# A change to a kernel

A Trainium2 kernel in raw Bass. Each change is traced through the code before it is run; then its result is given, and at the end why.

## The inputs

From the reference program:

~~~python
kernel_name = 'mk_adj_resnorm_d1_adj_r2_b3974e'
_drawn_inputs = setup_inputs
def setup_inputs(seed: int=0):
    np.random.seed(seed)
    _w = jnp.asarray
    def _rec_inputs():
        import jax
        import jax.numpy as jnp
        _gk = jax.random.key(seed)
        x = -0.0002928 + 1 * jax.random.normal(jax.random.fold_in(_gk, 1), (2048, 512), jnp.float32)
        _w = (1.0 + jnp.arange(2048, dtype=jnp.float32)) ** (-0.5)
        _w = _w / _w.mean()
        _pij = jnp.clip(0.00195312 * _w[:, None] * _w[None, :], 0.0, 1.0)
        _a = jax.random.uniform(jax.random.fold_in(_gk, 2), (2048, 2048)) < _pij
        _af = _a.astype(jnp.float32)
        adj = _af
        return (x, adj)
    x, adj = _rec_inputs()
    def _L0_gnn_setup():
        import jax, jax.numpy as jnp
        import numpy as np
        N = 2048
        D_IN = 512
        H = 16
        DH = D_IN // H
        ALPHA = 0.2
        MASK_VAL = -65500.0
        key = jax.random.key(seed)
        ks = jax.random.split(key, 7)
        x = jax.random.normal(ks[0], (N, D_IN), dtype=jnp.float32)
        adj = jax.random.randint(ks[1], (N, N), 0, 2).astype(jnp.float32)
        s = 1.0 / np.sqrt(D_IN)
        W_seq = jax.random.normal(ks[2], (D_IN, D_IN), dtype=jnp.float32) * s
        a1 = jax.random.normal(ks[3], (DH,), dtype=jnp.float32) / np.sqrt(DH)
        a2 = jax.random.normal(ks[4], (DH,), dtype=jnp.float32) / np.sqrt(DH)
        W_out = jax.random.normal(ks[5], (D_IN, D_IN), dtype=jnp.float32) * s
        b_out = jax.random.normal(ks[6], (D_IN,), dtype=jnp.float32) * 0.01
        return {'x': x, 'adj': adj, 'W_seq': W_seq, 'a1': a1, 'a2': a2, 'W_out': W_out, 'b_out': b_out}
    _L0_gnn_all = _L0_gnn_setup()
    _L0_gnn_in = {k: v for k, v in _L0_gnn_all.items() if k in ('W_seq', 'a1', 'a2', 'W_out', 'b_out')}
    del _L0_gnn_all
    return {'x': x, 'adj': adj, 'L0_gnn_W_seq': _L0_gnn_in['W_seq'], 'L0_gnn_a1': _L0_gnn_in['a1'], 'L0_gnn_a2': _L0_gnn_in['a2'], 'L0_gnn_W_out': _L0_gnn_in['W_out'], 'L0_gnn_b_out': _L0_gnn_in['b_out']}
def setup_inputs(seed=0):
    import zlib
    import numpy as np
    out = dict(_drawn_inputs(seed))
    spreads = {}
    factors = {'L0_gnn_b_out': 7.183}
    for name, (base, spread) in spreads.items():
        noise = np.random.default_rng([zlib.crc32(name.encode()), seed]).standard_normal(out[name].shape)
        drawn = base * np.exp(spread * noise) if base else spread * noise
        out[name] = jnp.asarray(drawn.astype(out[name].dtype))
    for name, factor in factors.items():
        out[name] = (out[name] * factor).astype(out[name].dtype)
    return out
~~~

## The kernel

This version passes the check below. Parts that the changes do not touch are left out, as marked.

~~~python
from contextlib import ExitStack
import concourse.bass as bass
from concourse import mybir
F32 = mybir.dt.float32
F16 = mybir.dt.float16
U32 = mybir.dt.uint32
I8 = mybir.dt.int8
F8 = mybir.dt.float8e4
ALU = mybir.AluOpType
ACT = mybir.ActivationFunctionType
AX = mybir.AxisListType
P = 128
N, D, H, DH = 2048, 512, 16, 32
NT = N // P
# ... lines 15 to 17 left out
HW = DH + 1
# ... lines 19 to 24 left out
RING = NT
GRP = 4
GROUPS = H // GRP
ITB = 3
BANKS = -(-NT // ITB)
FULL = NT // ITB * ITB
# ... lines 31 to 42 stand in the diff
LOW_AT = ((6, 10, 14),) + ((9,),) * (H - 1)
BEHIND_AT = (None, range(2, NT)) + (range(6, NT),) * (H - 3) + ((5, 6, 8, 9),)
FINISH_AT = (11, 12, 13)
THREE_AT = (9, 11, 12)
# ... lines 47 to 50 left out
def dve_count(h, jt):
    return sum(len(DVE_TILES[k]) for k in range(h)) + sum(j in DVE_TILES[h] for j in range(jt + 1))
def act_count(h, jt):
    return NT * h + jt + 1 - dve_count(h, jt)
def gat_kernel(nc, x, adj, W_seq, a1, a2, W_out, b_out, out):
    with ExitStack() as ctx:
        def sb(name, shape, dt):
            return ctx.enter_context(nc.sbuf_tensor(name, shape, dt))
        def sem(name):
            return ctx.enter_context(nc.semaphore(name))
        adj8 = sb("adj8", [P, NT, N], I8)
        Vp = sb("Vp", [P, H, NT, 2, VW], F16)
        acc = sb("acc", [P, NT, H * HW], F32)
        abc = sb("abc", [P, 2, N], F32)
        tring = sb("tring", [P, RING, N], I8)
        low = sb("low", [P, NT, VW], F32)
        cab = sb("cab", [P, GRP, NT, VW], F32)
        ab = sb("ab", [P, NT, 2 * H], F32)
# ... lines 69 to 71 left out
        seq = acc[:].rearrange("p t (h c) -> p t h c", c=HW)
# ... lines 73 to 76 left out
        half = D // 2
        WC = half + H
        flat = Vp[:].rearrange("p h t s c -> p (h t s c)")
        HV = NT * 2 * VW
        stage = flat[:, 0:2 * STAGE * N].bitcast(F32).rearrange("p (r n) -> p r n", r=STAGE)
        pairs = flat[:, 8 * HV:8 * HV + TURNED * NT // 2 * P].rearrange("p (r q i) -> p r q i", r=TURNED, q=NT // 2)
        Wx = flat[:, 12 * HV:].bitcast(F32)[:, 0:2 * KT * WC].rearrange("p (k s c) -> p k s c", k=KT, s=2)
        early = flat[:, 14 * HV + 256:15 * HV].bitcast(F32)
        nbs = early[:, 0:NT * H].rearrange("p (t h) -> p t h", t=NT)
        misc = early[:, NT * H:]
        ones, mx, most, mcol = misc[:, 0:P], misc[:, 128:160], misc[:, 160:192], misc[:, 192:193]
# ... lines 88 to 100 stand in the diff
        Wo_sb = abc[:, 0, :].rearrange("p (k n) -> p k n", k=KT)
        free = flat.bitcast(F32)
        def pair(k):
            return free[:, 2 * k * D:2 * (k + 1) * D].rearrange("p (r n) -> p r n", r=2)
# ... lines 105 to 112 left out
        shift = free[:, 16 * D + 20:16 * D + 22]
        idl = free[:, 17 * D:17 * D + P]
        mhalf = free[:, 16 * D + 18:16 * D + 19]
# ... lines 116 to 122 stand in the diff
        a12_spread, a12_copied = sem("a12_spread"), sem("a12_copied")
        a_spread, block_set, block_ready = sem("a_spread"), sem("block_set"), sem("block_ready")
        w_turned, w_copied, wa_made, wa_copied = sem("w_turned"), sem("w_copied"), sem("wa_made"), sem("wa_copied")
        x_loaded = [sem(f"x_loaded{r}") for r in range(XS)]
        adj_loaded = [sem(f"adj_loaded{r}") for r in range(STAGE)]
        ident0, ident, ident_l = sem("ident0"), sem("ident"), sem("ident_l")
        wa_prod, wa_ready = [sem("wa_prod1"), sem("wa_prod2")], sem("wa_ready")
        x_turned, x_copied, seq_made, ab_copied, seq_copied = (
# ... lines 131 to 137 stand in the diff
            sem(s) for s in ("ones_set", "mx_part", "mx_ready", "mx_turned", "mcol_ready", "mx_spread", "Mb_ready"))
        e_in, e_out, r_sum, r_in, r_out = (sem(s) for s in ("e_in", "e_out", "r_sum", "r_in", "r_out"))
        vsc_step, scales_set, e_scaled = sem("vsc_step"), sem("scales_set"), sem("e_scaled")
        xp_made, high_made, v_ready = sem("xp_made"), sem("high_made"), sem("v_ready")
        abc_loaded = [sem("abc_loaded0"), sem("abc_loaded1")]
        above, u_ready, t_ready, t_free = sem("above"), sem("u_ready"), sem("t_ready"), sem("t_free")
        bank0_done, low_copied, joined = sem("bank0_done"), sem("low_copied"), sem("joined")
        adj_done, adj_copied, fin_step = sem("adj_done"), sem("adj_copied"), sem("fin_step")
        wo_loaded, bout_loaded = sem("wo_loaded"), sem("bout_loaded")
        xr_loaded = [sem("xr_loaded0"), sem("xr_loaded1")]
        stored = [sem("stored0"), sem("stored1")]
        den_inv, rden_ready, mhalf_set = sem("den_inv"), sem("rden_ready"), sem("mhalf_set")
        hid_ready, h_turned, h_copied, z_made = (sem(s) for s in ("hid_ready", "h_turned", "h_copied", "z_made"))
        shift_ready, out_last = sem("shift_ready"), sem("out_last")
        z_ready, zneg_ready, e_ready, elu_ready, y_ready = (sem(s) for s in ("z_ready", "zneg_ready", "e_ready", "elu_ready", "y_ready"))
        stats_ready, mv_ready, v_eps, rstd_ready, out_ready = (sem(s) for s in ("stats_ready", "mv_ready", "v_eps", "rstd_ready", "out_ready"))
# ... lines 154 to 159 left out
        def turned_pairs(it):
            return pairs[:, it % TURNED].bitcast(I8).rearrange("p q (i s) -> p q s i", s=2)
        def wa_bank(n):
            return bank[6 + n][:, 0:2 * H].rearrange("p (r h) -> p r h", r=2)
        def column_parts(i, q):
            if i < NT - 1:
                return ((slice(0, D), bank[q]),)
            return (slice(0, D // 2), bank[q][:, 0:D // 2]), (slice(D // 2, D), bank[2][:, 0:D // 2])
        def slot(jt):
# ... lines 169 to 174 stand in the diff
            else:
                wait_turned(eng, jt)
# ... lines 177 to 183 stand in the diff
            else:
                eng.wait_ge(abc_loaded[h % 2], 16 * ((h + 1) // 2))
        def load_a(eng, r, a):
            eng.dma_start(a_row[:, r, :].rearrange("p (q d) -> p q d", d=DH),
                          a.rearrange("(o q d) -> o q d", o=1, q=1).to_broadcast([1, P // DH, DH])).then_inc(a12_loaded, 16)
        def load_w(eng, k):
            eng.dma_start(Wx[:, k, :, 0:half], W_seq[k * P:(k + 1) * P, :].rearrange("p (s c) -> p s c", s=2)).then_inc(w_loaded[k], 16)
        @block.sync
        def _(sp):
            def load_x(t):
                if t >= XS:
                    sp.wait_ge(x_turned, t - XS + 1)
                sp.dma_start(xs[:, t % XS, :], x_t(t)).then_inc(x_loaded[t % XS], 16)
            def load_adj(t):
                if t >= STAGE:
                    sp.wait_ge(adj_cast, t - STAGE + 1)
                sp.dma_start(stage[:, t % STAGE, :], adj_n[t // 2, t % 2]).then_inc(adj_loaded[t % STAGE], 16)
            load_a(sp, 0, a1)
            load_x(0)
            for k in range(0, KT, 2):
                load_w(sp, k)
            for t in range(1, XS - 2):
                load_x(t)
# ... lines 207 to 221 stand in the diff
                sp.dma_start(scratch.rearrange("h (g t n) -> t h g n", g=4, t=4)[t],
                             aT[2 * H * t:2 * H * t + H, :].rearrange("p (g n) -> p g n", g=4)).then_inc(a_stored[t], 16)
            for t in range(4):
                sp.wait_ge(a_stored[t], 16)
            for h in range(1, H):
                if h == 1:
                    sp.wait_ge(seq_made, NT)
                if h >= 2:
                    sp.wait_ge(t_ready, NT * (h - 1))
                sp.dma_start(row(h), scratch[h:h + 1, :].partition_broadcast(P)).then_inc(abc_loaded[h % 2], 16)
            sp.wait_ge(t_ready, NT * (H - 1))
            sp.dma_start(Wo_sb, W_out.rearrange("(k p) n -> p k n", p=P)).then_inc(wo_loaded, 16)
            sp.wait_ge(t_free, NT * (H - 2))
            sp.dma_start(bout, b_out.rearrange("(o d) -> o d", o=1).partition_broadcast(P)).then_inc(bout_loaded, 16)
            for i in range(NT + 2):
                r = i % 2
                if i < NT:
                    if i >= 2:
                        sp.wait_ge(y_ready, i - 1)
                    sp.dma_start(xr[:, r, :], x_t(i)).then_inc(xr_loaded[r], 16)
                if i >= 2:
                    if i <= NT:
                        sp.wait_ge(out_ready, i - 1)
                    else:
                        sp.wait_ge(out_last, 1)
                    sp.dma_start(out_n[(i - 2) // 2, i % 2], ot[:, r, :]).then_inc(stored[r], 16)
            for q in range(2):
                sp.wait_ge(stored[q], 16 * NT // 2)
        @block.tensor
        def _(pe):
# ... lines 252 to 254 left out
            def turn_x(t):
                r = t % 2
                pe.wait_ge(x_loaded[t % XS], 16 * (t // XS + 1))
                if t >= 2:
                    pe.wait_ge(x_copied, t - 1)
                for k in range(KT):
                    mm = pe.transpose(bank[r][:, k * P:(k + 1) * P], xs[:, t % XS, k * P:(k + 1) * P], idf)
                mm.then_inc(x_turned, 1)
            def project(t, parts=(BY_VECTOR[0],) + BY_PE + (BY_VECTOR[1],)):
# ... lines 264 to 269 stand in the diff
                        pe.wait_ge(wa_copied, BY_PE.index(k) + 1)
                    elif t == 0:
                        pe.wait_ge(wa_ready, 2 * (BY_VECTOR.index(k) + 1))
                    for s in range(2):
                        mm = pe.matmul(bank[2 + 2 * r + s][:, 0:WC], xT[:, r, k * P:(k + 1) * P], Wx[:, k, s, :],
                                       start=(k == BY_VECTOR[0]), stop=(k == BY_VECTOR[1]))
                return mm
            def turn_w(n):
                k = BY_PE[n]
                pe.wait_ge(w_loaded[k], 16)
                for j in range(KT):
                    mm = pe.transpose(bank[6 + n][:, j * P:(j + 1) * P], Wx[:, k, j // 2, j % 2 * P:(j % 2 + 1) * P], idf)
                mm.then_inc(w_turned, 1)
            def w_times_a(n):
                pe.wait_ge(w_copied, n + 1)
                for j in range(KT):
# ... lines 286 to 291 stand in the diff
                        mm.then_inc(row0_spread, 1)
            pe.wait_ge(ones_set, 1)
            warm(14)
            pe.wait_ge(a12_loaded, 32)
            pe.matmul(bank[5][:, 0:2 * DH], ones[0:1, :], a_row[:, :, 0:DH], start=True, stop=True).then_inc(a12_spread, 1)
            for r in range(2):
                mm = pe.matmul(bank[4][:, 4 * r:4 * (r + 1)], a_row[:, r, :], ones[0:1, 0:4], start=True, stop=True)
# ... lines 299 to 301 left out
            turn_x(0)
# ... lines 303 to 306 left out
            w_times_a(0)
            w_times_a(1)
            warm(4)
# ... lines 310 to 332 stand in the diff
            pe.wait_ge(mx_ready, 1)
            pe.transpose(bank[6][0:2 * H, 0:P], mx, idf).then_inc(mx_turned, 1)
# ... lines 335 to 345 stand in the diff
                    b, c = it // ITB, it % ITB
                    mm = pe.matmul(bank[b][:, c * 2 * VW:(c + 1) * 2 * VW],
                                   slot(jt)[:, it * P:(it + 1) * P].bitcast(F8), Vp[:, h, jt, :, :],
                                   start=(jt == 0 and c == 0), stop=(jt == NT - 1), skip_group_check=True)
                return mm
            def adj_products(s):
                it, g = s % NT, s // NT
                pe.wait_ge(v_ready, GRP * (g + 1) + 1)
                if s == 0:
                    pe.wait_ge(Mb_ready, 1)
# ... lines 356 to 359 left out
                for jt in range(NT):
                    for part in range(2):
                        mm = pe.matmul(bank[6 + s % 2][:, 0:GRP * HW], adj8[:, jt, it * P:(it + 1) * P].bitcast(F8),
                                       Vp[:, GRP * g:GRP * (g + 1), jt, part, HW:VW],
                                       start=(jt == 0 and part == 0), stop=(jt == NT - 1 and part == 1))
                mm.then_inc(adj_done, 1)
            for h in range(H):
# ... lines 367 to 377 stand in the diff
                if h == H - 1:
                    for b in range(BANKS):
                        for jt in range(NT - LAST, NT):
                            if b == 0:
                                pe.wait_ge(t_ready, NT * h + jt + 1)
                            mm = mask_products(h, jt, range(b * ITB, min((b + 1) * ITB, NT)))
                        if b == 0:
                            mm.then_inc(bank0_done, 1)
                    mm.then_inc(t_free, LAST)
# ... lines 387 to 412 left out
        def _(act):
# ... lines 414 to 416 left out
            def copy_x(t):
                r = t % 2
                act.wait_ge(x_turned, t + 1)
                if t >= 2:
                    act.wait_ge(seq_made, t - 1)
                act.copy(xT[:, r, :], bank[r]).then_inc(x_copied, 1)
            def copy_w(n):
                act.wait_ge(w_turned, n + 1)
                act.copy(WT[:, n, :], bank[6 + n]).then_inc(w_copied, 1)
            def cast_adj(it):
                r = it % 2
                act.wait_ge(adj_loaded[it % STAGE], 16 * (it // STAGE + 1))
                if it >= 2:
# ... lines 430 to 438 stand in the diff
            def copy_wa(n):
                act.wait_ge(wa_made, n + 1)
                act.copy(Wx[:, BY_PE[n], :, half:WC], wa_bank(n)).then_inc(wa_copied, 1)
            copy_x(0)
            copy_w(0)
            copy_w(1)
# ... lines 445 to 476 stand in the diff
                    high = act.activation(Vp[:, k, tiles, 0, s * HW:(s + 1) * HW], xp[:, tiles, s, :], ACT.Copy, scale=1.0 / LO[s])
                high.then_inc(high_made, 1)
            def copy_adj_sums(s):
                it, g = s % NT, s // NT
                act.wait_ge(adj_done, s + 1)
                act.activation(acc[:, it, GRP * HW * g:GRP * HW * (g + 1)], bank[6 + s % 2][:, 0:GRP * HW],
# ... lines 483 to 485 left out
            def copy_low(tiles):
                for s in range(2):
# ... lines 488 to 490 left out
                    else:
                        into, made = low[:, FULL, s * HW:(s + 1) * HW], bank[BANKS - 1][:, VW + s * HW:VW + (s + 1) * HW]
                    copied = act.activation(into, made, ACT.Copy, scale=1.0 / LO[s])
                return copied
            for h in range(H):
                row_loaded(act, h)
# ... lines 497 to 510 stand in the diff
                    if h == 0 and jt == 5:
                        act.wait_ge(r_in, 1)
                        act.activation(ab[:, :, 0:H], ab[:, :, 0:H], ACT.Exp, scale=SLOPE - 1.0).then_inc(r_out, 1)
                    if h > 0 and jt < BEHIND_AT[h][0] and among:
                        copy_adj_sums(among.pop(0))
                    if h > 0 and jt == SUMS_AT[h]:
                        act.wait_ge(joined, h - 1)
                        act.wait_ge(t_free, NT * h)
                        copy_low(slice(0, FULL))
                        copy_low(slice(FULL, NT)).then_inc(low_copied, 1)
# ... lines 521 to 527 left out
            copy_low(slice(0, ITB)).then_inc(low_copied, 1)
            act.wait_ge(t_free, NT * H)
            copy_low(slice(ITB, FULL))
            copy_low(slice(FULL, NT)).then_inc(low_copied, 1)
            def turn_hidden(i):
# ... lines 533 to 535 left out
                act.copy(hT[:, i % 2, :], bank[6 + i % 2]).then_inc(h_copied, 1)
            turn_hidden(0)
            turn_hidden(1)
            for i in range(NT):
# ... lines 540 to 542 left out
                for n, (c, _) in enumerate(column_parts(i, r)):
                    act.wait_ge(z_ready, i + 1 + n)
                    act.activation(et[:, r, c], zt[:, r, c], ACT.Relu, scale=-1.0).then_inc(zneg_ready, 1)
                    act.wait_ge(zneg_ready, i + 1 + n)
                    act.activation(et[:, r, c], et[:, r, c], ACT.Exp, scale=-1.0).then_inc(e_ready, 1)
                if i + 2 < NT:
                    turn_hidden(i + 2)
                if i >= 1:
# ... lines 551 to 553 left out
                    act.activation(ot[:, q, :], yt[:, q, :], ACT.Identity, bias=shift[:, q:q + 1],
                                   scale=rstd[:, q:q + 1]).then_inc(out_ready, 1)
        @block.vector
        def _(dve):
            dve.memset(ones, 1.0).then_inc(ones_set, 1)
            dve.wait_ge(a12_spread, 1)
            dve.tensor_copy(a12[:, 0:DH], bank[5][:, 0:DH]).then_inc(a12_copied, 1)
            dve.tensor_scalar(a12[:, DH:2 * DH], bank[5][:, DH:2 * DH], -1.0, None, ALU.mult).then_inc(a12_copied, 1)
            dve.wait_ge(a_spread, 1)
            dve.wait_ge(block_set, 4)
            dve.tensor_tensor(a_block, bank[4][:, 0:8].rearrange("p (r h) -> p r h", r=2), own_rows, ALU.mult).then_inc(block_ready, 1)
            dve.wait_ge(a12_copied, 2)
            for n, k in enumerate(BY_VECTOR):
                dve.wait_ge(w_loaded[k], 16)
                dve.tensor_tensor(wtmp[0][:, k].rearrange("p (s h) d -> p s h d", s=2),
                                  Wx[:, k, :, 0:half].rearrange("p s (h d) -> p s h d", d=DH),
                                  a12[:, 0:DH].unsqueeze(1).unsqueeze(1).to_broadcast([P, 2, H // 2, DH]), ALU.mult).then_inc(wa_prod[0], 1)
                for r in range(2):
                    dve.wait_ge(wa_prod[r], n + 1)
                    dve.tensor_reduce(Wx[:, k, r, half:WC], wtmp[r][:, k], AX.X, ALU.add).then_inc(wa_ready, 1)
            def fix_adj(it):
                r, rows = it % 2, tring[:, it, :].bitcast(U32)
                dve.wait_ge(adj_cast, it + 1)
                dve.tensor_scalar(noedge[:, 4 * r:4 * r + 4], deg[:, r:r + 1].to_broadcast([P, 4]), 0.0, EDGE,
                                  ALU.is_equal, ALU.mult).then_inc(noedge_set, 1)
# ... lines 579 to 635 stand in the diff
            dve.tensor_scalar(vinv.bitcast(U32), vsc[:].bitcast(U32), EXPONENT, EXPONENT, ALU.bitwise_and, ALU.bitwise_xor).then_inc(vsc_step, 1)
            dve.tensor_scalar(vsc[:].bitcast(U32), vsc[:].bitcast(U32), EXPONENT, None, ALU.bitwise_and).then_inc(vsc_step, 1)
            dve.tensor_copy(Mb, Mps[:, 0:H]).then_inc(Mb_ready, 1)
            Mrow = Mb.unsqueeze(1).to_broadcast([P, NT, H])
            dve.wait_ge(vsc_step, 3)
            def scale_factors(n, heads):
                dve.wait_ge(e_out, 2 * n + 2)
                for s in range(2):
                    dve.scalar_tensor_tensor(out=Es[:, :, s, heads], in0=E[:, :, s, heads], scalar=LO[s] * TOP / 2,
                                             in1=vinv[:, heads].unsqueeze(1).to_broadcast([P, NT, heads.stop - heads.start]),
                                             op0=ALU.mult, op1=ALU.mult).then_inc(e_scaled, 1)
            scale_factors(0, slice(0, 1))
            dve.wait_ge(e_scaled, 2)
            dve.wait_ge(scales_set, 1)
            dve.wait_ge(seq_copied, NT)
            def values(k, tiles=slice(0, NT)):
                n = tiles.stop - tiles.start
                dve.tensor_tensor(xp[:, tiles], seq[:, tiles, k, :].unsqueeze(2).to_broadcast([P, n, 2, HW]),
                                  Es[:, tiles, :, k:k + 1].to_broadcast([P, n, 2, HW]), ALU.mult).then_inc(xp_made, 1)
            def split_low(k, tiles=slice(0, NT)):
                dve.wait_ge(high_made, k + 2 if k > 0 else 1 + PARTS.index(tiles))
                for s in range(2):
                    low = dve.scalar_tensor_tensor(out=Vp[:, k, tiles, 1, s * HW:(s + 1) * HW],
                                                   in0=Vp[:, k, tiles, 0, s * HW:(s + 1) * HW], scalar=-LO[s],
                                                   in1=xp[:, tiles, s, :], op0=ALU.mult, op1=ALU.add)
                low.then_inc(v_ready, 1)
# ... lines 662 to 669 left out
            def finish(step, first, n, done, tiles=slice(0, NT)):
# ... lines 671 to 680 left out
                if step == 2:
                    dve.wait_ge(fin_step, 3 * done + 2)
                    dve.tensor_tensor(acc_h, acc_h, part[0], ALU.add).then_inc(fin_step, 1)
            def inverse(n, tiles, heads):
                dve.reciprocal(rden[:, tiles, heads], seq[:, tiles, heads, DH]).then_inc(den_inv, 1)
                dve.wait_ge(den_inv, n + 1)
# ... lines 687 to 722 stand in the diff
                        dve.tensor_scalar(ab[:, :, 0:H], ab[:, :, 0:H], 0.0, None, ALU.max).then_inc(r_in, 1)
                    if h == H - 1 and jt == SUMS_AT[h]:
                        for step in range(3):
                            finish(step, h - GRP, 1, h - GRP)
                        dve.wait_ge(fin_step, 3 * (h - GRP + 1))
                        inverse(0, slice(0, NT), slice(0, H - GRP))
                    if h > 0 and jt == SUMS_AT[h]:
# ... lines 730 to 733 left out
                        join(h - 1, slice(FULL, NT)).then_inc(joined, 1)
# ... lines 735 to 737 left out
                    for k, at in zip(SPLITS[h], VALUES_AT[h]):
                        if jt == at:
                            dve.wait_ge(v_ready, k + 1)
# ... lines 741 to 745 left out
            def hidden(i):
                if i >= HID:
                    dve.wait_ge(h_turned, i - HID + 1)
                dve.tensor_tensor(hid[:, i % HID, :].rearrange("p (h d) -> p h d", h=H), seq[:, i, :, 0:DH],
                                  rden[:, i, :].unsqueeze(2).to_broadcast([P, H, DH]), ALU.mult).then_inc(hid_ready, 1)
            for part, tiles in enumerate((slice(0, ITB), slice(ITB, NT))):
# ... lines 752 to 755 left out
                else:
                    join(H - 1, slice(ITB, FULL))
                    join(H - 1, slice(FULL, NT)).then_inc(joined, 1)
# ... lines 759 to 768 left out
            def bias(i, c, made, n):
                dve.wait_ge(z_made, n)
                dve.tensor_tensor(zt[:, i % 2, c], made, bout[:, c], ALU.add).then_inc(z_ready, 1)
            def elu(i, c, n):
# ... lines 773 to 776 left out
                dve.scalar_tensor_tensor(out=yt[:, r, c], in0=zt[:, r, c], scalar=0.0, in1=et[:, r, c],
                                         op0=ALU.max, op1=ALU.add).then_inc(elu_ready, 1)
                dve.wait_ge(elu_ready, n)
                dve.wait_ge(xr_loaded[r], 16 * (i // 2 + 1))
                dve.scalar_tensor_tensor(out=yt[:, r, c], in0=yt[:, r, c], scalar=-1.0, in1=xr[:, r, c],
                                         op0=ALU.add, op1=ALU.add).then_inc(y_ready, 1)
# ... lines 783 to 813 left out
        def _(pool):
# ... lines 815 to 821 left out
            pool.affine_select(out=own_rows, in_=own_rows, compare_op=ALU.is_ge, fill=0.0, base=0,
                               pattern=[[0, 2], [-DH, 4]], channel_multiplier=1).then_inc(block_set, 1)
# ... lines 824 to 872 left out
~~~

## The check

Each version is built for the chip and then run in the instruction-level simulator with its race detector on. The run must end, and the outputs must be finite and agree with the reference within bounds. A version can fail by a data race, a semaphore race, a deadlock, NaN or inf, wrong values, a read of memory that it has not written, or a refusal by the build. The simulator fills memory that was never written with NaN and refuses most reads of bytes that still belong to an earlier tile.

## Change 1, to the kernel above

~~~diff
--- before.py
+++ after.py
@@ -31,12 +31,16 @@
 BY_PE, BY_VECTOR = (1, 3), (0, 2)
 XS, STAGE, TURNED = 6, 4, 4
 FIVE, SIX, SEVEN = (1, 4, 7, 10, 13), (1, 4, 6, 9, 11, 14), (1, 3, 6, 8, 10, 12, 14)
-DVE_TILES = (SIX, SIX, SEVEN, SEVEN, SIX, SIX, SIX, FIVE, SIX, SIX, SIX, FIVE, SIX, SEVEN, SEVEN, FIVE)
+DVE_TILES = ((1, 3, 4, 6, 7, 8), SIX, SEVEN, SEVEN, SIX, SIX, SIX, FIVE, SIX, SIX, SIX, FIVE, SIX, SEVEN, SEVEN, FIVE)
 MID, MID_AT = (0,) + (2,) * (H - 1), 7
 ROUNDS = (4, 4, 4, 4, 4, 4, 4, 4, 4, 4, 4, 4, 5, 5, 6, 0)
 SPLITS = ((1, 2, 3), (4,), (5,), (6,), (7,), (8,), (9,), (10,), (11,), (12,), (13,), (14,), (15,), (), (), ())
 PARTS = (slice(0, 4), slice(4, NT))
-SOON = 3 * N // 4
+EARLY = 9
+FIRST, SECOND, WHOLE = slice(0, N // 2), slice(N // 2, N), slice(0, N)
+DVE_EARLY = {10: (1,), 11: (3, 4), 12: (6,), 13: (7,), 14: (8,)}
+ACT_EARLY = {10: 0, 12: 2, 14: 5}
+AND_EARLY = {12: (0, 1), 13: (2,), 14: (3, 4), 15: (5, 6)}
 SUMS_AT = (None, 1) + (4,) * (H - 2)
 VALUES_AT = ((3, 7, 11),) + ((1,),) * (H - 1)
 HIGH_AT = ((5, 9, 13),) + ((6,),) * (H - 1)
@@ -88,13 +92,14 @@
         Mb, vinv = misc[:, 196:196 + H], misc[:, 228:228 + H]
         idf = misc[:, 372:372 + P]
         ones16 = ones.bitcast(F16)
-        E = tring[:, NT - 1, :].bitcast(F32).rearrange("p (t s h) -> p t s h", t=NT, s=2)
         mxc = misc[:, 244:244 + 8 * H].rearrange("p (c k) -> p c k", c=4)
         deg = flat[:, 15 * HV + P:15 * HV + P + 4].bitcast(F32)
         noedge = flat[:, 15 * HV + P + 4:15 * HV + P + 8].bitcast(I8)
         spare = cab[:].rearrange("p g t c -> p (g t c)")
         a_row = spare[0:1, 0:2 * P].rearrange("p (r c) -> p r c", r=2)
         a_block, own_rows = (spare[:, 2 * P + 8 * k:2 * P + 8 * (k + 1)].rearrange("p (r h) -> p r h", r=2) for k in range(2))
+        E = spare[:, 512:1024].rearrange("p (t s h) -> p t s h", t=NT, s=2)
+        row0 = spare[:, 2048:2048 + N]
         WT = spare[:, 1024:1024 + 2 * D].rearrange("p (k n) -> p k n", k=2)
         a12 = adj8[:, 0, 0:8 * DH].bitcast(F32)
         wtmp = [acc[:, (2 + r) * KT:(3 + r) * KT, 0:D].rearrange("p k (h d) -> p k h d", h=H) for r in range(2)]
@@ -116,7 +121,7 @@
         sums = ctx.enter_context(nc.psum_tensor("sums", [P, BANKS, 512], F32))
         bank = [sums[:, k, :] for k in range(BANKS)]
         bank += [ctx.enter_context(nc.psum_tensor(f"bank{k}", [P, 512], F32))[:] for k in range(BANKS, 8)]
-        row0_bank = (bank[0], bank[0], bank[1], bank[0])
+        row0_bank = (bank[6], bank[7], bank[6], bank[7])
         Mps = bank[6][:, 2 * P:2 * P + 2 * H]
         scratch = nc.dram_tensor("a_rows", [H, N], F32, kind="Internal")
         w_loaded, a12_loaded = [sem(f"w_loaded{k}") for k in range(KT)], sem("a12_loaded")
@@ -131,7 +136,8 @@
             sem(s) for s in ("x_turned", "x_copied", "seq_made", "ab_copied", "seq_copied"))
         adj_cast, noedge_set, adj_fixed = (sem(s) for s in ("adj_cast", "noedge_set", "adj_fixed"))
         adj_turned = [sem(f"adj_turned{r}") for r in range(TURNED)]
-        adj_ready = [sem("adj_ready0"), sem("adj_ready1")]
+        adj_ready, nbs_made = sem("adj_ready"), sem("nbs_made")
+        u_first, above_first, t_first = sem("u_first"), sem("above_first"), sem("t_first")
         a_turned, a_copied, row0_spread, row0_copied = (sem(s) for s in ("a_turned", "a_copied", "row0_spread", "row0_copied"))
         a_stored, most_ready = [sem(f"a_stored{t}") for t in range(4)], sem("most_ready")
         ones_set, mx_part, mx_ready, mx_turned, mcol_ready, mx_spread, Mb_ready = (
@@ -169,6 +175,8 @@
             return tring[:, jt, :]
         def wait_turned(eng, it):
             eng.wait_ge(adj_turned[it % TURNED], 16 * (it // TURNED + 1))
+        def mask_columns(h, jt):
+            return SECOND if h == 0 and jt < EARLY else WHOLE
         def slot_free(eng, h, jt):
             if h > 0:
                 eng.wait_ge(t_free, NT * (h - 1) + jt + 1)
@@ -177,7 +185,7 @@
         def projected(t, columns):
             return sums[:, 2 + 2 * (t % 2):4 + 2 * (t % 2), columns]
         def row(h):
-            return abc[:, h % 2, :]
+            return abc[:, h % 2, :] if h > 0 else row0
         def row_loaded(eng, h):
             if h == 0:
                 eng.wait_ge(row0_copied, 4)
@@ -207,15 +215,15 @@
             def turn_adj(it):
                 sp.wait_ge(adj_fixed, it + 1)
                 if it >= TURNED:
-                    sp.wait_ge(adj_ready[it % 2], (it - TURNED) // 2 + 1)
+                    sp.wait_ge(adj_ready, it - TURNED + 1)
                 sp.dma_start(pairs[:, it % TURNED], tring[:, it, :].bitcast(F16), transpose=True).then_inc(adj_turned[it % TURNED], 16)
             for t in range(NT):
                 load_adj(t)
-                if t >= STAGE - 1:
-                    turn_adj(t - STAGE + 1)
+                if t >= STAGE:
+                    turn_adj(t - STAGE)
                 if t + XS - 2 < NT:
                     load_x(t + XS - 2)
-            for t in range(NT - STAGE + 1, NT):
+            for t in range(NT - STAGE, NT):
                 turn_adj(t)
             sp.wait_ge(a_copied, 1)
             for t in range(4):
@@ -264,6 +272,7 @@
                 r = t % 2
                 pe.wait_ge(x_copied, t + 1)
                 if t >= 2:
+                    pe.wait_ge(ab_copied, t - 1)
                     pe.wait_ge(seq_copied, t - 1)
                 for k in parts:
                     if t == 0 and k in BY_PE:
@@ -286,6 +295,9 @@
                     mm = pe.matmul(wa_bank(n)[:, :, j * H // KT:(j + 1) * H // KT], WT[:, n, j * P:(j + 1) * P], a_block, start=True, stop=True)
                 mm.then_inc(wa_made, 1)
             def spread_row0(c, tiles):
+                pe.wait_ge(ab_copied, tiles[-1] + 1)
+                if c >= 2:
+                    pe.wait_ge(row0_copied, c - 1)
                 for t in tiles:
                     mm = pe.transpose(row0_bank[c][:, t % 4 * P:(t % 4 + 1) * P], ab[:, t, 0:1].to_broadcast([P, P]), idf)
                     if t % 4 == 3:
@@ -310,23 +322,16 @@
             project(0, BY_VECTOR[:1])
             turn_x(1)
             project(0, BY_PE + BY_VECTOR[1:]).then_inc(seq_made, 1)
-            for t in range(1, NT - 2):
-                turn_x(t + 1)
+            pe.wait_ge(wa_copied, 2)
+            for t in range(1, NT):
+                if t + 1 < NT:
+                    turn_x(t + 1)
+                else:
+                    spread_row0(3, range(12, 14))
                 project(t).then_inc(seq_made, 1)
-            turn_x(NT - 1)
-            pe.wait_ge(x_copied, NT - 1)
-            pe.wait_ge(ab_copied, 12)
-            spread_row0(0, range(0, 4))
-            project(NT - 2).then_inc(seq_made, 1)
-            pe.wait_ge(row0_copied, 1)
-            spread_row0(1, range(4, 8))
-            pe.wait_ge(x_copied, NT)
-            spread_row0(2, range(8, 12))
-            project(NT - 1).then_inc(seq_made, 1)
-            pe.wait_ge(row0_copied, 2)
-            pe.wait_ge(ab_copied, NT - 1)
-            spread_row0(3, range(12, 15))
-            pe.wait_ge(ab_copied, NT)
+                if t in (4, 8, 12):
+                    spread_row0(t // 4 - 1, range(t - 4, t))
+            spread_row0(3, range(14, 15))
             spread_row0(3, range(15, NT))
             pe.wait_ge(seq_copied, NT - 1)
             warm(5)
@@ -335,11 +340,11 @@
             warm(5)
             pe.wait_ge(mcol_ready, 1)
             pe.matmul(Mps, mcol[0:2 * H, :].to_broadcast([2 * H, P]), idf[0:2 * H, 0:2 * H], start=True, stop=True).then_inc(mx_spread, 1)
+            pe.wait_ge(row0_copied, 4)
             for g in range(4):
                 mm = pe.transpose(bank[7][:, g * P:(g + 1) * P], ab[:, 4 * g:4 * (g + 1), :].rearrange("p t c -> p (t c)"), idf)
             mm.then_inc(a_turned, 1)
             warm(24)
-            pe.wait_ge(row0_copied, 4)
             pe.wait_ge(seq_copied, NT)
             def mask_products(h, jt, tiles):
                 for it in tiles:
@@ -367,11 +372,15 @@
                 pe.wait_ge(v_ready, h + 2 if h > 0 else 1)
                 if h > 0:
                     pe.wait_ge(joined, h)
+                if h == 0:
+                    for jt in range(EARLY):
+                        if jt == PARTS[1].start:
+                            pe.wait_ge(v_ready, 2)
+                        pe.wait_ge(t_first, jt + 1)
+                        mask_products(h, jt, range(NT // 2))
                 for jt in range(NT if h < H - 1 else NT - LAST):
-                    if h == 0 and jt == PARTS[1].start:
-                        pe.wait_ge(v_ready, 2)
                     pe.wait_ge(t_ready, NT * h + jt + 1)
-                    mask_products(h, jt, range(NT)).then_inc(t_free, 1)
+                    mask_products(h, jt, range(NT // 2 if h == 0 and jt < EARLY else 0, NT)).then_inc(t_free, 1)
                     if jt == MID_AT:
                         for s in round_range(h)[:MID[h]]:
                             adj_products(s)
@@ -430,9 +439,15 @@
                     act.wait_ge(noedge_set, it - 1)
                 act.activation(tring[:, it, :], stage[:, it % STAGE, :], ACT.Copy, scale=EDGE,
                                accum_out=deg[:, r:r + 1]).then_inc(adj_cast, 1)
-            def copy_adj(it):
-                wait_turned(act, it)
-                act.copy(adj8[:].rearrange("p (q s) n -> p q s n", s=2)[:, :, :, it * P:(it + 1) * P], turned_pairs(it)).then_inc(adj_ready[1], 1)
+            def copy_ab(t):
+                act.wait_ge(seq_made, t + 1)
+                act.copy(ab[:, t, :].rearrange("p (s h) -> p s h", s=2), projected(t, slice(half, WC))).then_inc(ab_copied, 1)
+            def copy_seq(t):
+                act.wait_ge(seq_made, t + 1)
+                if t == NT - 1:
+                    act.wait_ge(nbs_made, NT)
+                act.copy(seq[:, t, :, 0:DH].rearrange("p (s h) d -> p s h d", s=2),
+                         projected(t, slice(0, half)).rearrange("p s (h d) -> p s h d", d=DH)).then_inc(seq_copied, 1)
             def copy_row0(c):
                 act.wait_ge(row0_spread, c + 1)
                 act.copy(row(0)[:, c * 512:(c + 1) * 512], row0_bank[c]).then_inc(row0_copied, 1)
@@ -445,32 +460,33 @@
             copy_wa(0)
             copy_wa(1)
             copy_x(1)
-            cast_adj(0)
-            for t in range(NT - 1):
-                if t > 0:
+            def sign(h, jt, columns):
+                return act.activation(slot(jt)[:, columns], row(h)[:, columns], ACT.Sign, bias=ab[:, jt, H + h:H + h + 1], scale=-1.0)
+            for t in range(NT):
+                if 0 < t < NT - 1:
                     copy_x(t + 1)
-                if t == NT - 2:
-                    copy_row0(0)
-                cast_adj(t + 1)
-                if t % 2 == 1 and t > 1:
-                    copy_adj(t - 2)
-            copy_adj(NT - 3)
-            copy_row0(1)
-            copy_row0(2)
-            copy_adj(NT - 1)
-            def sign(h, jt, columns=slice(0, N)):
-                return act.activation(slot(jt)[:, columns], row(h)[:, columns], ACT.Sign, bias=ab[:, jt, H + h:H + h + 1], scale=-1.0)
-            act.wait_ge(row0_copied, 3)
-            act.wait_ge(ab_copied, 1)
-            slot_free(act, 0, 0)
-            sign(0, 0, slice(0, SOON))
+                if t >= 1:
+                    copy_ab(t - 1)
+                    copy_seq(t - 1)
+                    cast_adj(t - 1)
+                if t in (5, 9, 13):
+                    copy_row0(t // 4 - 1)
+                if t in ACT_EARLY:
+                    jt = ACT_EARLY[t]
+                    act.wait_ge(ab_copied, jt + 1)
+                    act.wait_ge(row0_copied, 2)
+                    slot_free(act, 0, jt)
+                    sign(0, jt, FIRST).then_inc(u_first, 1)
             copy_row0(3)
+            copy_seq(NT - 1)
+            def mask(h, jt):
+                slot_free(act, h, jt)
+                sign(h, jt, mask_columns(h, jt)).then_inc(u_ready, 1)
             def factors(n, heads):
                 act.wait_ge(e_in, n + 1)
                 act.activation(E[:, :, 1, heads], E[:, :, 0, heads], ACT.Exp, scale=-SLOPE).then_inc(e_out, 1)
                 act.wait_ge(e_out, 2 * n + 1)
                 act.activation(E[:, :, 0, heads], E[:, :, 0, heads], ACT.Exp, scale=-1.0).then_inc(e_out, 1)
-            factors(0, slice(0, 1))
             def split_high(k, tiles=slice(0, NT)):
                 act.wait_ge(xp_made, k + 2 if k > 0 else 1 + PARTS.index(tiles))
                 for s in range(2):
@@ -497,14 +513,14 @@
                 among, behind = ([], []) if h == 0 else (list(round_range(h - 1)[:MID[h - 1]]), list(round_range(h - 1)[MID[h - 1]:]))
                 for jt in range(NT):
                     if jt not in DVE_TILES[h]:
-                        slot_free(act, h, jt)
-                        if h == 0 and jt == NT - 1:
-                            act.wait_ge(e_scaled, 4)
-                        sign(h, jt, slice(SOON, N) if h == 0 and jt == 0 else slice(0, N)).then_inc(u_ready, 1)
+                        mask(h, jt)
                     if h == 0 and jt == 0:
+                        factors(0, slice(0, 1))
+                    if h == 0 and jt == 2:
                         split_high(0, PARTS[0])
-                    if h == 0 and jt == 2:
+                        cast_adj(NT - 1)
                         split_high(0, PARTS[1])
+                    if h == 0 and jt == 3:
                         factors(1, slice(1, H))
                         act.wait_ge(a_turned, 1)
                         act.copy(aT, bank[7]).then_inc(a_copied, 1)
@@ -579,57 +595,67 @@
                 dve.wait_ge(noedge_set, it + 1)
                 dve.tensor_tensor(rows, rows, noedge[:, 4 * r:4 * r + 4].bitcast(U32).to_broadcast([P, N // 4]),
                                   ALU.bitwise_or).then_inc(adj_fixed, 1)
-            def copy_ab(t):
-                dve.wait_ge(seq_made, t + 1)
-                dve.tensor_copy(ab[:, t, :].rearrange("p (s h) -> p s h", s=2), projected(t, slice(half, WC))).then_inc(ab_copied, 1)
-                dve.tensor_reduce(nbs[:, t, :].rearrange("p (s h) -> p s h", s=2),
-                                  projected(t, slice(0, half)).rearrange("p s (h d) -> p s h d", d=DH), AX.X, ALU.max,
-                                  apply_absolute_value=True).then_inc(mx_part, 1)
-            def copy_seq(t):
-                dve.tensor_copy(seq[:, t, :, 0:DH].rearrange("p (s h) d -> p s h d", s=2),
-                                projected(t, slice(0, half)).rearrange("p s (h d) -> p s h d", d=DH)).then_inc(seq_copied, 1)
+            def magnitudes(t, values):
+                dve.tensor_reduce(nbs[:, t, :].rearrange("p (s h) -> p s h", s=2), values, AX.X, ALU.max,
+                                  apply_absolute_value=True).then_inc(nbs_made, 1)
             def largest(c, tiles):
                 dve.wait_ge(ab_copied, tiles.stop)
-                dve.wait_ge(mx_part, tiles.stop + 2 * c)
+                dve.wait_ge(nbs_made, tiles.stop)
                 dve.tensor_reduce(mxc[:, c, 0:H], ab[:, tiles, H:2 * H].rearrange("p t h -> p h t"), AX.X, ALU.min,
                                   negate=True).then_inc(mx_part, 1)
                 dve.tensor_reduce(mxc[:, c, H:2 * H], nbs[:, tiles].rearrange("p t h -> p h t"), AX.X,
                                   ALU.max).then_inc(mx_part, 1)
             def copy_adj(it):
                 wait_turned(dve, it)
-                dve.tensor_copy(adj8[:].rearrange("p (q s) n -> p q s n", s=2)[:, :, :, it * P:(it + 1) * P], turned_pairs(it)).then_inc(adj_ready[0], 1)
-            def above_row(h, jt, columns=slice(0, N)):
+                dve.tensor_copy(adj8[:].rearrange("p (q s) n -> p q s n", s=2)[:, :, :, it * P:(it + 1) * P], turned_pairs(it)).then_inc(adj_ready, 1)
+            def above_row(h, jt, columns):
                 return dve.tensor_scalar(slot(jt)[:, columns], row(h)[:, columns], ab[:, jt, H + h:H + h + 1], -1.0, ALU.is_gt, ALU.mult)
-            fix_adj(0)
+            def join_adj(jt, columns):
+                words = slot(jt)[:, columns].bitcast(U32)
+                return dve.tensor_tensor(words, adj8[:, jt, columns].bitcast(U32), words, ALU.bitwise_and)
+            def join_first(jt):
+                dve.wait_ge(adj_ready, NT // 2)
+                if jt in DVE_TILES[0]:
+                    dve.wait_ge(above_first, dve_count(0, jt))
+                else:
+                    dve.wait_ge(u_first, act_count(0, jt))
+                join_adj(jt, FIRST).then_inc(t_first, 1)
             for t in range(NT):
-                if t + 1 < NT:
-                    fix_adj(t + 1)
-                if t % 2 == 1:
-                    copy_adj(t - 1)
+                if t >= 2:
+                    fix_adj(t - 2)
+                if t >= 4:
+                    copy_adj(t - 4)
+                for jt in DVE_EARLY.get(t, ()):
+                    dve.wait_ge(row0_copied, 2)
+                    slot_free(dve, 0, jt)
+                    above_row(0, jt, FIRST).then_inc(above_first, 1)
+                for jt in AND_EARLY.get(t, ()):
+                    join_first(jt)
                 if t == NT - 1:
-                    dve.wait_ge(row0_copied, 3)
-                    slot_free(dve, 0, 1)
-                    above_row(0, 1, slice(0, SOON))
-                copy_ab(t)
-                if t < NT - 1:
-                    copy_seq(t)
-                if t % 4 == 3 and t < NT - 1:
-                    largest(t // 4, slice(t - 3, t + 1))
-                if t == NT - 2:
-                    largest(3, slice(t - 2, t + 1))
-                    dve.wait_ge(mx_part, NT - 1 + 8)
-                    dve.tensor_reduce(most, mxc.rearrange("p c k -> p k c"), AX.X, ALU.max).then_inc(most_ready, 1)
+                    fix_adj(NT - 2)
+                    copy_adj(NT - 4)
+                if t >= 1:
+                    dve.wait_ge(seq_copied, t)
+                    magnitudes(t - 1, seq[:, t - 1, :, 0:DH].rearrange("p (s h) d -> p s h d", s=2))
+                if t % 4 == 0 and t > 0:
+                    largest(t // 4 - 1, slice(t - 4, t))
+            largest(3, slice(NT - 4, NT - 1))
+            dve.wait_ge(mx_part, 8)
+            dve.tensor_reduce(most, mxc.rearrange("p c k -> p k c"), AX.X, ALU.max).then_inc(most_ready, 1)
+            dve.wait_ge(seq_made, NT)
+            dve.tensor_copy(ab[:, NT - 1, :].rearrange("p (s h) -> p s h", s=2), projected(NT - 1, slice(half, WC))).then_inc(ab_copied, 1)
+            magnitudes(NT - 1, projected(NT - 1, slice(0, half)).rearrange("p s (h d) -> p s h d", d=DH))
             dve.wait_ge(most_ready, 1)
             dve.wait_ge(ab_copied, NT)
             dve.scalar_tensor_tensor(out=mx[:, 0:H], in0=ab[:, NT - 1, H:2 * H], scalar=-1.0, in1=most[:, 0:H],
                                      op0=ALU.mult, op1=ALU.max)
-            dve.wait_ge(mx_part, NT + 8)
+            dve.wait_ge(nbs_made, NT)
             dve.tensor_tensor(mx[:, H:2 * H], nbs[:, NT - 1, :], most[:, H:2 * H], ALU.max).then_inc(mx_ready, 1)
-            copy_seq(NT - 1)
+            join_first(EARLY - 2)
             dve.wait_ge(mx_turned, 1)
             dve.tensor_reduce(mcol[0:2 * H, :], bank[6][0:2 * H, 0:P], AX.X, ALU.max).then_inc(mcol_ready, 1)
+            join_first(EARLY - 1)
             dve.wait_ge(mx_spread, 1)
-            wait_turned(dve, NT - 1)
             dve.tensor_tensor(E[:, :, 0, 0:1], ab[:, :, H:H + 1], Mps[:, 0:1].unsqueeze(1).to_broadcast([P, NT, 1]), ALU.add).then_inc(e_in, 1)
             dve.tensor_scalar(vsc[:], Mps[:, H:2 * H], TINY, None, ALU.max).then_inc(vsc_step, 1)
             dve.wait_ge(vsc_step, 1)
@@ -687,36 +713,39 @@
                 dve.tensor_tensor(rden[:, tiles, heads], rden[:, tiles, heads],
                                   vsc[:, heads].unsqueeze(1).to_broadcast([P, tiles.stop - tiles.start, heads.stop - heads.start]),
                                   ALU.mult).then_inc(rden_ready, 1)
+            def compare(h, jt):
+                slot_free(dve, h, jt)
+                above_row(h, jt, mask_columns(h, jt)).then_inc(above, 1)
             values(0, PARTS[0])
+            row_loaded(dve, 0)
+            compare(0, 1)
+            split_low(0, PARTS[0])
+            values(0, PARTS[1])
+            copy_adj(NT - 3)
+            split_low(0, PARTS[1])
+            fix_adj(NT - 1)
+            dve.wait_ge(Mb_ready, 1)
+            dve.tensor_tensor(E[:, :, 0, 1:H], ab[:, :, H + 1:2 * H], Mrow[:, :, 1:H], ALU.add).then_inc(e_in, 1)
+            copy_adj(NT - 2)
+            compare(0, 3)
+            scale_factors(1, slice(1, H))
+            copy_adj(NT - 1)
             for h in range(H):
                 row_loaded(dve, h)
-                def compare(jt):
-                    slot_free(dve, h, jt)
-                    above_row(h, jt, slice(SOON, N) if h == 0 and jt == 1 else slice(0, N)).then_inc(above, 1)
                 for jt in range(NT):
-                    if jt + 1 in DVE_TILES[h]:
-                        compare(jt + 1)
+                    if jt + 1 in DVE_TILES[h] and (h, jt) not in ((0, 0), (0, 2)):
+                        compare(h, jt + 1)
                     if h == 0 and jt == 0:
-                        for s in range(2):
-                            dve.wait_ge(adj_ready[s], NT // 2)
+                        dve.wait_ge(adj_ready, NT)
                     if jt in DVE_TILES[h]:
                         dve.wait_ge(above, dve_count(h, jt))
                     else:
                         dve.wait_ge(u_ready, act_count(h, jt))
-                    words = slot(jt).bitcast(U32)
-                    dve.tensor_tensor(words, adj8[:, jt, :].bitcast(U32), words, ALU.bitwise_and).then_inc(t_ready, 1)
-                    if h == 0 and jt == 0:
-                        split_low(0, PARTS[0])
+                    join_adj(jt, mask_columns(h, jt)).then_inc(t_ready, 1)
                     if h == 0 and jt == 1:
-                        values(0, PARTS[1])
-                        dve.wait_ge(Mb_ready, 1)
-                        dve.tensor_tensor(E[:, :, 0, 1:H], ab[:, :, H + 1:2 * H], Mrow[:, :, 1:H], ALU.add).then_inc(e_in, 1)
-                    if h == 0 and jt == 2:
-                        split_low(0, PARTS[1])
-                        scale_factors(1, slice(1, H))
                         dve.wait_ge(e_scaled, 4)
                         dve.wait_ge(scales_set, 2)
-                    if h == 0 and jt == 3:
+                    if h == 0 and jt == 2:
                         dve.wait_ge(a_turned, 1)
                         dve.tensor_tensor(ab[:, :, 0:H], ab[:, :, 0:H], Mrow, ALU.add).then_inc(r_sum, 1)
                         dve.wait_ge(r_sum, 1)
~~~

### Trace

1. Hunks in order.
 - Constants: `DVE_TILES[0]` becomes (1,3,4,6,7,8); `SOON` goes; `EARLY`, `FIRST/SECOND/WHOLE`, `DVE_EARLY`, `ACT_EARLY`, `AND_EARLY` arrive.
 - Views: `E` moves from `tring` slot 15 to `spare[512:1024]` (cab); new `row0` at `spare[2048:4096]`.
 - `row0_bank` moves from banks 0,0,1,0 to 6,7,6,7.
 - Semaphores: one `adj_ready`; new `nbs_made`, `u_first`, `above_first`, `t_first`.
 - Helpers `mask_columns`, `row(0)=row0`.
 - SP: `turn_adj` runs one later and waits on `adj_ready`.
 - PE: `project` adds a wait on `ab_copied`; `spread_row0` moves among the projections; the first-half products of nine tiles come early.
 - ACT: takes over `copy_ab`/`copy_seq`, loses `copy_adj`, makes early signs.
 - DVE: `magnitudes`, all `copy_adj`, early compares and joins, reordered preamble of head 0.

2. Space in `spare`. cab is GRP*NT*VW = 4*16*66 = 4224 floats if VW = 2*HW = 66 (`VW + s * HW` and `HW:VW` fit that). `a_row` 0:256, `a_block`/`own_rows` 256:272, `E` 512:1024 (16*2*16 = 512), `WT` 1024:2048, `row0` 2048:4096. All disjoint and within 4224. Where `xp` and `Es` lie is left out, as are other users of `cab`; no guess.

3. Is `cab` written by head-sums while `row0` or `E` lives? `copy_low` for h>=1 writes `low`; `joined`/cab users start at h=1 `SUMS_AT` jt=1, after `t_free` of all head 0 (`act.wait_ge(t_free, NT * h)`). By then row0 signs are over. `E` for heads 1..15 is read by `scale_factors(1)` before head 0's loop. Closed on the printed part.

4. Slot and `tring` slot 15. E formerly lay there, hence `e_scaled` 4 was waited before sign 15. With E moved, that wait is not needed. `slot_free(h=0)` waits `wait_turned(eng, jt)`: 16*(jt//4+1) on `adj_turned[jt%4]`, so the transpose has read the slot before a sign overwrites it.

5. Does the adjacency ring deadlock? SP order: load_adj(t) for t>=4 waits `adj_cast >= t-3`, then turn_adj(t-4) waits `adj_fixed >= t-3`, and for it>=4 `adj_ready >= it-3`. load_x(t+4) waits `x_turned >= t+4-6+1 = t-1`.
 ACT at loop t casts t-1; DVE at loop t fixes t-2, copies t-4, then waits seq_copied t.
 Trip t=4 on SP: adj_cast>=1, from ACT trip 1. turn_adj(0) needs adj_fixed 1, from DVE trip 2. DVE trip 2 comes after DVE trip 1, which waits seq_copied 1 (ACT trip 1). ACT trip 1: copy_x(2) needs x_turned 3, PE `turn_x(2)` needing x_loaded for tile 2, loaded early. Fine.
 DVE trip 4: fix_adj(2) needs adj_cast 3 (ACT trip 3); copy_adj(0) needs turn 0, issued at SP t=4. SP reaches t=4 after load_x(7) at t=3, waiting x_turned 2. Fine.
 Middle trip, SP t=10: adj_cast>=7 (ACT trip 7); turn_adj(6) needs adj_fixed 7 (DVE trip 8) and adj_ready 3 (copy_adj(2), DVE trip 6). load_x(14) needs x_turned 9, PE t=7.
 DVE trip 10: fix 8, copy_adj(6) needs turn 6, SP t=10. ACT cast(8) at trip 9 needs load_adj(8), SP t=8, behind turn_adj(3) at t=7 (adj_fixed 4, DVE trip 5). No cycle.

6. Early masks at ACT. t=10: jt=0, needs ab_copied 1, row0_copied 2, turned 0. row0_copied 2 comes from `copy_row0(1)` at ACT trip 9 — same trip family, earlier. It needs row0_spread 2: PE after project(8), `spread_row0(1, 4..7)`, waiting ab_copied 8. ACT copy_ab(7) is at trip 8, before trip 9. Good. copy_row0(0) at ACT trip 5 needs spread_row0(0) after project(4), needing ab_copied 4, ACT trip 4. PE reaches project(4) after turn_x(5): x_copied 4 (copy_x(3), trip 2). project(4) waits x_copied 5 (copy_x(4), trip 3), seq_copied 3. Good. Copy 2 at ACT trip 13 needs spread after project(12), ab_copied 12 (trip 12), row0_copied 1. Good.
 ACT t=12: jt=2 needs turn 2, SP t=6. t=14: jt=5, turn 5, SP t=9. ACT act trip 14 waits on SP t=9, which needs DVE trip 7 (adj_fixed 6) and copy_adj(1) at trip 5. Good.
 Act tiles below 9 of head 0: 0, 2, 5. These are ACT_EARLY's three. Good.

7. DVE early: t=10 jt 1 (turn 1), t=11 jts 3,4, t=12 jt 6, t=13 jt 7 (turn 7 at SP t=11), t=14 jt 8 (turn 8 at SP t=12). SP t=12 turn_adj(8): adj_fixed 9 (DVE trip 10), adj_ready 5 (copy_adj(4), trip 8). Good. Joins: `join_first(0)` at t=12 needs adj_ready 8: copy_adj(7) is DVE trip 11. Good; the FIRST columns 0..1023 of adj8 come from copies it 0..7. u_first: act_count(0,0) = 1; available from ACT trip 10. join 1: above_first dve_count(0,1) = 1. t=13 jt 2: act_count = 3-1 = 2, ACT trip 12. t=14 jts 3,4: above_first 2, 3. t=15 jts 5,6: act_count(0,5) = 6-3 = 3, ACT trip 14; above_first dve_count(0,6) = 4. Later `EARLY-2` = 7: 5; `EARLY-1` = 8: 6. above_first reaches 6. ACT trip 14 does not depend on DVE trip 15. Good.

8. `a12` occupies adj8[:,0,0:256] early. copy_adj(0) at DVE trip 4 writes it; its reader is the earlier `wtmp` product on the same DVE, long finished and awaited by `wa_prod`. `wtmp` lies in acc tiles 8..15, columns 0:512, where `seq` now receives ACT writes. copy_seq(8) on ACT follows seq_made 9, which follows project(0), which waited `wa_ready` 4 through PE. Both `wa_prod` products and reduces precede. Closed.

9. Cross-engine on PSUM banks 2..5 of `projected`. Readers of tile t: ACT copy_ab and copy_seq; then project(t+2) waits `ab_copied >= t+1` and `seq_copied >= t+1`. DVE reads magnitudes from `seq` in SBUF for t<15. For tile 15, DVE reads ab and magnitudes from banks 4,5... tile 15 is r=1: banks 4,5. ACT's copy_seq(15) reads the same banks; `act.wait_ge(nbs_made, NT)` orders it after DVE. Does nbs_made 16 imply the DVE `tensor_copy` is done? It is earlier on DVE's in-order queue. Closed.
 The count of ab_copied mixes engines: ACT 15 increments, then DVE's after seq_made 16. Could DVE's increment precede ACT's copy_ab(14), meeting a wait for 15 by the wrong one? DVE at t=15 waits seq_copied 15, which ACT increments after copy_ab(14); so DVE's is ordered after. `ab_copied` to DVE: same. seq_copied is ACT only. Good.

10. Banks 6, 7 for row0: prior users are turn_w/wa_bank. `wa_bank` read by copy_wa on ACT; spread follows `pe.wait_ge(wa_copied, 2)`. c=2 waits row0_copied 1, c=3 waits 2. In spread for c=3: range(12,14) at t=15 waits ab_copied 14 (`tiles[-1]+1`); ACT copy_ab(13) is trip 14, no dependency on project(15). Good. Then spread(14): ab_copied 15, ACT trip 15; this needs seq_made 15. spread(15) needs 16, DVE.
 After that PE transposes mx into bank 6, cols 0:128: row0 c=2 in bank 6 read by copy_row0(2) on ACT. Is there a wait? `mx_ready` comes from DVE after ab_copied NT and nbs_made. Does that chain order ACT's copy_row0(2) (trip 13)? DVE waits seq_copied 15, incremented at ACT trip 15, after trip 13 in ACT order, and c=3 had only row0_copied 2. ACT's in-order completion covers it: seq_copied 15 follows copy_row0(2). Good. `warm` banks are left out; the warm lines between sit at unseen banks.
 Bank 7 transposes wait row0_copied 4, now before them. row0_copied 4 needs ACT copy_row0(3), after trip 15, needing row0_spread 4. Good. But Mps in bank 6 beside mx: DVE reads bank 6 for mcol, then mcol_ready orders PE. Mps readers are DVE, until `Mb_ready`; adj_products waits it.

11. ACT after the loop: copy_row0(3), copy_seq(15) waits nbs_made 16 — DVE reaches it after `largest` and seq_made 16; project(15) is issued before spread(14). PE: project(15) waits ab_copied 14, seq_copied 14, x_copied 16 (copy_x(15), trip 14). Good. Trip 15 skips copy_x. copy_x total: 0,1 and t+1 for t=1..14, so 2..15. Good.
 copy_x waits seq_made t-1 for xT reuse; copy_x(t+1) at trip t needs seq_made t, i.e. project(t-1). Project(t-1) needs seq_copied t-2, i.e. copy_seq(t-3), trip t-2. Good. PE t=1: turn_x(2) needs x_copied 1. Good.

12. cast counters. cast_adj(it) waits noedge_set it-1 for it>=2: at trip it+1; DVE fix_adj(it-2) at trip it. DVE trip it waits earlier seq_copied it-1. Good. cast(14) at trip 15 needs load_adj(14): SP t=14 after turn_adj(9) at t=13. cast(14) also needs noedge_set 13, fix_adj(12), DVE trip 14. DVE trip 14: copy_adj(10) needs turn 10, SP t=14: adj_fixed 11 (trip 12), adj_ready 7. SP t=14 load_adj first waits adj_cast 11 (trip 11). Good. DVE trip 15: fix_adj(13), copy_adj(11) (turn 11, SP t=15: load_adj(15) needs adj_cast 12; adj_fixed 12), then fix_adj(14), which needs adj_cast 15 = ACT trip 15, after copy_seq(14), not dependent on DVE beyond trip 14's fix. copy_adj(12): turn 12 is SP's tail, needing adj_fixed 13 and adj_ready 9. Good.
 Then DVE waits seq_copied 15. cast_adj(15) at ACT, head 0 jt=2, needs load_adj(15) and noedge_set 14 (fix 13). fix_adj(15) on DVE waits it after split_low(0, PARTS[1]).

13. Head 0 ACT/DVE handshake. ACT: row_loaded; jt=0: mask(0,0) SECOND, waiting turned 0; factors(0) needs e_in 1 (DVE). Jt=2: mask(0,2), then split_high PARTS[0] needs xp_made 1: DVE values PARTS[0] after e_out 2, e_scaled, scales_set 1, seq_copied 16. Good. cast_adj(15), split_high PARTS[1] needs xp_made 2: DVE values PARTS[1] comes after split_low PARTS[0] needing high_made 1. Then DVE copy_adj(13) needs turn 13, SP tail: adj_fixed 14, adj_ready 10; done. split_low PARTS[1] high_made 2. fix_adj(15): adj_cast 16, done before split_high 2. Then e_in 2, copy_adj(14): turn 14 needs adj_fixed 15, adj_ready 11. compare(0,3); scale_factors(1) waits e_out 4: ACT jt=3 has factors(1) needing e_in 2. jt=3 is a DVE tile, no mask. Good. copy_adj(15): turn 15 needs adj_fixed 16, adj_ready 12. Good. Order of DVE copies: 12 (trip 15), 13, 14, 15; adj_ready total 16.
 Then ACT waits a_turned 1: PE transposes. PE after `row0_copied 4`. Good.

14. Does early writing corrupt `pairs` or Vp? `Vp[:, 0..]` head 0 occupies flat 0:HV, overlapping `stage` (0 to 2*4*2048 = 16384 fp16). HV = 16*2*66 = 2112, so stage spans heads 0..7. split_high(0, PARTS[0]) writes Vp head 0 = flat 0:2112 covering PARTS[0] tiles 0..3: 4*132 = 528 elements, i.e. stage row 0, first 264 floats. Stage row 0 (flat 0:4096) holds adj 12. cast_adj(12) is done on ACT at trip 13. Row 3 (flat 12288:16384) holds adj 15. So head 0 does not touch adj 15. Written low parts by DVE: split_low after high. Fine. Heads 1..3 in `SPLITS[0]` at jt 3,7,11: values; high at 5: heads up to flat 4*2112 = 8448, within rows 0..2; cast long done anyhow.
 `pairs` sits at 8*HV = 16896, size 4*8*128*... = 4*16/2*128*... the slice is TURNED*NT//2*P = 4096 → TURNED(4)×8×128; each is one fp16 pair. To 20992 < 10*HV. Heads 8,9, later. `noedge`/`deg` at 15*HV; nbs/misc in head 14. Untouched until later heads.

15. vsc, mcol and mx unchanged. `mx_part` counts: largest makes 2 per chunk, 4 chunks = 8; `dve.wait_ge(mx_part, 8)`. largest(3, 12..15 exclusive: 12,13,14) waits ab_copied 15, nbs_made 15. Chunk c at t=4,8,12: nbs_made t = magnitudes(t-1), just issued. Good.
 `magnitudes` for t<15 reads `seq` in acc rather than PSUM; values equal F32 copies. Good.

16. PE early products and accumulation. For h=0: jt 0..8 mask_products tiles 0..7, start at jt==0 and c==0: banks 0,1,2 (it 0,3,6). Bank 2 holds tiles 6,7,8; tile 8 (c=2) is in the second half. In the main loop jt=0, range(8,16): tile 8 c=2 start False in bank 2; its bits were cleared by tile 6's start and untouched since at those columns, so overwrite. Tile 9 starts bank 3. Good. jt order per tile: tiles 0..7 get jt 0..8, then 9..15 in the main loop. stop at 15. Good.
 Vp waits: v_ready 1 then 2 at jt=4. v_ready is later >=2. Good. Banks 0..5 prior users: project banks 2..5 — PE waits seq_copied NT before; bank 2 read also by DVE for tile 15 in banks 4,5, before nbs_made, before seq_copied 16. Banks 0,1 turned x: read by ACT copy_x before. Good.
 Slots: t_first jt+1 in jt order: joins 0..8 in order. Good. The main loop waits t_ready jt+1.

17. Race between PE reading FIRST columns of slot jt and ACT/DVE writing SECOND: disjoint bytes. Sign SECOND on ACT for slot jt writes after turned. Does the join for FIRST happen before head 1 overwrites? slot_free(h=1) waits t_free jt+1, after PE's early products in order. Good. Adjacency `tring` reading by DMA: done.
 join_adj bitcast: slot[:, 0:1024] I8 to U32, 256 words; legal.
 Main join jt=0 waits adj_ready 16, so SECOND columns are in. above counts: compare(0,1) and (0,3) pre-issued, loop skips jt 0 and 2 for them; tile 4 at jt=3, 6 at 5, 7, 8. Order 1,3,4,6,7,8 matches dve_count. u_ready for 0,2,5,9..15 in order.
 ACT tile 9 onward WHOLE; FIRST never done early. Good.

18. Reader hazards on ab: at DVE jt==2, `ab[:, :, 0:H]` gets Mrow added after a_turned; readers of ab[:, :, 0:1] are spread transposes, earlier on PE. ACT's biases read columns H: onward. Then ACT exp at jt 5 waits r_in. Where r_in is issued: `jt == 2` block. Fine. DVE waits a_turned at jt 2, PE issues before products. ACT copy aT from bank 7 with adj_products later on bank 7: `adj_products(s)` unseen waits; MID[0]=0 so none in head 0's middle, ROUNDS[0] later as before.
 E reads of head 0 (factors(1)) on ACT write E columns 1:H; e_in by DVE. `scale_factors(0)` reads column 0:1 only. Good. E in spare 512:1024 vs earlier content: none printed. `abc`: row(1) still loads at seq_made NT into abc slot 1; row0 no longer in abc slot 0, where other content (e.g. xT, xs?) is unseen. row(2) into abc slot 0 waits t_ready 16. Which buffers `xs`/`xT` occupy is left out.

19. `row0` at spare 2048:4096 is written by copy_row0(0) at ACT trip 5. If `xs`, `xT`, `xp` or `Es` shared that range, the move would collide, but the printed declarations show no such user; lines 69 to 76 and 105 to 112 are not shown. `join`'s `cab` use starts with heads ≥1.
 DVE reads row0 early at columns 0:1024 after row0_copied 2. ACT self-read also waits it. Main SECOND reads after row_loaded 4. Good.

20. Weighing. Every wait traced has a reachable producer, every count matches, and the banks' readers are ordered. The riskiest new access is the PE's overwrite of bank 6 with `mx` over row0 chunk 2, closed by `dve.wait_ge(seq_copied, t)` at t=15 behind ACT's trip-13 copy; next is the mixed `ab_copied`, closed by the same line. The residue is unseen layout of `xp`, `Es` and `xs`. The forecast is a pass.

Verdict before the run: it passes the check (chance of passing: 77 in 100).

### Result

The version passed the check.

## Why change 1 passed

A near version failed with a data race:

~~~text
PsumBankConflict: PSUM bank conflict (core 0): PE WRITE(bank7) and the earlier Activation READ(bank7) both use PSUM bank 7, partitions 0-31, and nothing orders them: the earlier instruction is Activation instruction #75 and engine PE is only synchronized with Activation instructions through #74.
Prior Instruction I-7606 : ACT TensorCopy wait:S[row0_spread]>=4 out=[dt.float32@cab_set+3584:[[4224, 128], [1, 512]]] in=[dt.float32@bank7_set:[[512, 128], [1, 512]]]  update:S[row0_copied]++1
[cut]
~~~

From that version to this one:

~~~diff
--- before.py
+++ after.py
@@ -341,9 +341,9 @@
             pe.wait_ge(mcol_ready, 1)
             pe.matmul(Mps, mcol[0:2 * H, :].to_broadcast([2 * H, P]), idf[0:2 * H, 0:2 * H], start=True, stop=True).then_inc(mx_spread, 1)
+            pe.wait_ge(row0_copied, 4)
             for g in range(4):
                 mm = pe.transpose(bank[7][:, g * P:(g + 1) * P], ab[:, 4 * g:4 * (g + 1), :].rearrange("p t c -> p (t c)"), idf)
             mm.then_inc(a_turned, 1)
             warm(24)
-            pe.wait_ge(row0_copied, 4)
             pe.wait_ge(seq_copied, NT)
             def mask_products(h, jt, tiles):
~~~

The place that could most easily break is PSUM bank 7. The change sets `row0_bank = (bank[6], bank[7], bank[6], bank[7])`, so chunk 3 of row 0 is spread into bank 7 and read out by `copy_row0(3)` on ACT. Soon afterwards PE transposes `ab` into the same bank with `pe.transpose(bank[7][:, g * P:(g + 1) * P], ...)`.

What orders the two is `pe.wait_ge(row0_copied, 4)`, now placed before that loop. Only four copies increment `row0_copied`, all on ACT in order, so 4 means the bank 7 read has ended.

In the near version the same wait stood after `warm(24)`, behind the transposes. Its message names the pair: PE WRITE(bank7) against the ACT TensorCopy I-7606, which waits `row0_spread` >= 4 and increments `row0_copied`; PE was synchronized with ACT only through #74, the instruction just before it. The waits PE had already passed did not cover that last copy.

The rule that any two engines on one bank and quadrant must be ordered is the Trainium skill's (PSUM — Partial Sum Buffer); the message reports a breach of it. In the kernel before the change chunk 3 used `bank[0]`, so the late wait did no harm there.

On a chip. No chip run of this version is shown, and a pass in the simulator leaves that open.

The trace in hindsight. The forecast was right. Step 10 decided it: "Bank 7 transposes wait row0_copied 4, now before them", with `copy_row0(3)` as producer. Step 20 nevertheless ranked bank 6 as the riskiest access; the near run shows bank 7 was the tight one.

Step 14 holds: the slice is 16384, HV is 2112, and both "PARTS[0] tiles 0..3: 4*132 = 528 elements" and all of head 0 lie in row 0. Step 16 slips in "bank 2 read also by DVE for tile 15 in banks 4,5": tile 15 lies in banks 4 and 5 only, as step 9 has it, and the conclusion is unchanged. Step 8 puts the `wtmp` product that reads `a12` on DVE alone; the printed DVE code makes only `wtmp[0]`, so `wtmp[1]` is made in lines left out, and DVE's wait on `wa_prod[1]` covers that product. Step 20's "closed by the same line" for `ab_copied` agrees with step 9.

Steps 2, 18 and 19 rested on left-out lines about `xp`, `Es`, `xs` and the rest of `spare`; the pass settles those doubts for the simulator. `VW = 66` was inferred; the message's row of 4224 agrees.

To carry over. When a change moves a PSUM result to another bank, check that the wait on its last reader stands before, not after, the next write by another engine to that bank.
